# A change to a kernel

A Trainium2 kernel in raw Bass. Each change is traced through the code before it is run; then its result is given, and at the end why.

## The inputs

From the reference program:

~~~python
kernel_name = 'mk_prb_d1_jaxref_r4_950e2f'
_drawn_inputs = setup_inputs
def setup_inputs(seed: int=0):
    np.random.seed(seed)
    _w = jnp.asarray
    def _L0_attn_setup():
        import jax, jax.numpy as jnp
        import numpy as np
        B, S, E, H = (4, 512, 256, 16)
        HD = E // H
        key = jax.random.key(seed)
        ks = jax.random.split(key, 5)
        scale = 1.0 / np.sqrt(E)
        x = jax.random.normal(ks[0], (B, S, E), dtype=jnp.float32)
        Wqkv = jax.random.uniform(ks[1], (E, 3 * E), dtype=jnp.float32, minval=-scale, maxval=scale)
        bqkv = jax.random.uniform(ks[2], (3 * E,), dtype=jnp.float32, minval=-scale, maxval=scale)
        Wout = jax.random.uniform(ks[3], (E, E), dtype=jnp.float32, minval=-scale, maxval=scale)
        bout = jax.random.uniform(ks[4], (E,), dtype=jnp.float32, minval=-scale, maxval=scale)
        return {'x': x, 'Wqkv': Wqkv, 'bqkv': bqkv, 'Wout': Wout, 'bout': bout}
    _L0_attn_in = _L0_attn_setup()
    def _L0_ffn_setup():
        import jax, jax.numpy as jnp
        import numpy as np
        B, S, H, F, E = (4, 512, 256, 1024, 8)
        key = jax.random.key(seed)
        ks = jax.random.split(key, 8)
        s = 1.0 / np.sqrt(H)
        sf = 1.0 / np.sqrt(F)
        return {'x': jax.random.normal(ks[0], (B, S, H), jnp.float32), 'wr': jax.random.uniform(ks[1], (H, E), jnp.float32, -s, s), 'br': jax.random.uniform(ks[2], (E,), jnp.float32, -s, s), 'w1': jax.random.uniform(ks[3], (E, H, F), jnp.float32, -s, s), 'b1': jax.random.uniform(ks[4], (E, F), jnp.float32, -s, s), 'w2': jax.random.uniform(ks[5], (E, F, H), jnp.float32, -sf, sf), 'b2': jax.random.uniform(ks[6], (E, H), jnp.float32, -sf, sf)}
    _L0_ffn_in = _L0_ffn_setup()
    _d = {'L0_attn_x': _L0_attn_in['x'], 'L0_attn_Wqkv': _L0_attn_in['Wqkv'], 'L0_attn_bqkv': _L0_attn_in['bqkv'], 'L0_attn_Wout': _L0_attn_in['Wout'], 'L0_attn_bout': _L0_attn_in['bout'], 'L0_ffn_wr': _L0_ffn_in['wr'], 'L0_ffn_br': _L0_ffn_in['br'], 'L0_ffn_w1': _L0_ffn_in['w1'], 'L0_ffn_b1': _L0_ffn_in['b1'], 'L0_ffn_w2': _L0_ffn_in['w2'], 'L0_ffn_b2': _L0_ffn_in['b2']}
    _x0 = _d['L0_attn_x']
    _d['L0_attn_x'] = jax.random.normal(jax.random.fold_in(jax.random.key(seed), 1), (1, 4096, 256), dtype=_x0.dtype)
    del _x0
    return _d
def setup_inputs(seed=0):
    import zlib
    import numpy as np
    out = dict(_drawn_inputs(seed))
    spreads = {}
    factors = {'L0_attn_Wqkv': 6.394, 'L0_ffn_b1': 4.473, 'L0_ffn_b2': 3.143, 'L0_attn_bout': 3.301}
    for name, (base, spread) in spreads.items():
        noise = np.random.default_rng([zlib.crc32(name.encode()), seed]).standard_normal(out[name].shape)
        drawn = base * np.exp(spread * noise) if base else spread * noise
        out[name] = jnp.asarray(drawn.astype(out[name].dtype))
    for name, factor in factors.items():
        out[name] = (out[name] * factor).astype(out[name].dtype)
    return out
~~~

## The kernel

This version passes the check below. Parts that the changes do not touch are left out, as marked.

~~~python
import concourse.bass as bass
from concourse import mybir
from contextlib import ExitStack
F32 = mybir.dt.float32
BF16 = mybir.dt.bfloat16
I32 = mybir.dt.int32
ACT = mybir.ActivationFunctionType
ALU = mybir.AluOpType
X_AXIS = mybir.AxisListType.X
P = 128
S = 4096
E = 256
H = 16
D = E // H
KH = E // P
TILES = S // P
EPS = 1e-5
PARTS = 3
SPLIT_ROWS = 6 * D
SHIFT_ROWS = SPLIT_ROWS + PARTS
QB = 512
NQB = S // QB
UNITS = H * NQB
QT = QB // P
KT = S // P
KCHUNK = 1024
NKC = S // KCHUNK
CHUNKS = QT * NKC
ITEMS = CHUNKS + 1
BATCH = 8
NBATCH = KT // BATCH
PBUFS = 16
STBUFS = 3
VCOL = 32
KBUFS = 3
DMA = 16
QUERY_GROUPS = ((0, 3, 0), (3, 2, 1), (5, 1, 2))
KEY_GROUPS = ((0, 3, 0), (3, 2, 0), (5, 1, 0))
N_EXPERTS = 8
F = 1024
FT = F // P
RB = 256
RT = RB // P
BLOCKS = S // RB + N_EXPERTS - 1
SLOTS = BLOCKS * RB
COUNT_STEPS = S // RB
def wait(engine, sem, value):
    if not isinstance(value, int) or value > 0:
        engine.wait_ge(sem, value)
def wait_alone(engine, sem, value, turns):
    wait(engine, sem, value)
    engine.sem_inc(turns, 1)
def ring_base(step):
    return 0 if isinstance(step, int) and step == -2 else 33 + ITEMS * step
def build(nc, x, w_qk, w_vr, b_qk, b_vr, w_out, b_out, w1, b1, w2, b2,
          c_ident, c_identb, c_sel, c_before, c_ones, c_route, c_tokens, out):
    ctx = ExitStack()
    with ctx:
        def sb(name, shape, dtype=F32):
            return ctx.enter_context(nc.sbuf_tensor(name, shape, dtype))
        def sem(name):
            return ctx.enter_context(nc.semaphore(name))
        q_parts = nc.dram_tensor("q_parts", (H, PARTS, D, S), BF16).ap()
        k_parts = nc.dram_tensor("k_parts", (H, PARTS, D, S), BF16).ap()
        xn_rows = nc.dram_tensor("xn_rows", (S, E), F32).ap()
        slot_tokens = nc.dram_tensor("slot_tokens", (SLOTS, 1), I32).ap()
        y_rows = nc.dram_tensor("y_rows", (SLOTS, E), F32).ap()
        x_sb = sb("x_sb", [P, TILES, E])
# ... lines 69 to 88 left out
        before = sb("before", [P, P])
# ... lines 90 to 109 left out
        slot_tok = sb("slot_tok", [P, SLOTS // P], I32)
        gather_now = sb("gather_now", [P, 2, RT], I32)
        keys = sb("keys", [P, KBUFS * S], BF16)
        q_max = sb("q_max", [P, 2, QB], BF16)
        q_exp = sb("q_exp", [P, 2, QB], BF16)
        v_unit = sb("v_unit", [P, 2, KT, VCOL])
        pv_sb = sb("pv_sb", [P, QB])
        chunk_max = sb("chunk_max", [P, QT, NKC])
        neg_max = sb("neg_max", [P, 2, QT])
        rest = sb("rest", [P, 2, QT])
        max_parts = sb("max_parts", [P, PARTS * QT], BF16)
        max_rows = sb("max_rows", [PARTS * QT, 2, P], BF16)
        inv_sum = sb("inv_sum", [P, QT])
        wqk_sb = sb("wqk_sb", [P, KH, 2 * E])
        wvr_sb = sb("wvr_sb", [P, KH, E + N_EXPERTS])
        wout_sb = sb("wout_sb", [P, KH, E])
        bqk_sb = sb("bqk_sb", [P, 4])
        bvr_sb = sb("bvr_sb", [P, E + N_EXPERTS])
        bout_sb = sb("bout_sb", [P, E])
        ident = sb("ident", [P, P])
        identb = sb("identb", [P, P], BF16)
        sel = sb("sel", [P, D + 1])
        stats = sb("stats", [P, TILES, 6])
        mean_var = sb("mean_var", [P, TILES, 2])
        var_eps = sb("var_eps", [P, TILES])
        std = sb("std", [P, TILES])
        rstd = sb("rstd", [P, TILES])
        newton = sb("newton", [P, TILES])
        newton2 = sb("newton2", [P, TILES])
        qk_f32 = sb("qk_f32", [P, 2, 512])
        qk_rest = sb("qk_rest", [P, 2, 512])
        qk_stage = sb("qk_stage", [P, 2, PARTS, 512], BF16)
        scores = sb("scores", [P, KT, N_EXPERTS])
        oT = sb("oT", [P, 2, KH, P])
        ring = ctx.enter_context(nc.psum_tensor("ring", [P, 2, 2, 512], F32))
        st = ctx.enter_context(nc.psum_tensor("st", [P, STBUFS, 512], F32))
        pv = ctx.enter_context(nc.psum_tensor("pv", [P, 512], F32))
        def bank(n):
            return ring[:, n // 2, n % 2, :]
        x_loaded = [sem(f"x_loaded{c}") for c in range(4)]
        w_loaded = sem("w_loaded")
        vec = sem("vec")
        var_ready = sem("var_ready")
# ... lines 153 to 170 left out
        qe_loaded = [sem(f"qe_loaded{n}") for n in range(2)]
        ones_ready = sem("ones_ready")
        ring_full = sem("ring_full")
        ring_free = sem("ring_free")
        st_ready = sem("st_ready")
        exp_done = sem("exp_done")
        pv_done = sem("pv_done")
        pv_copied = sem("pv_copied")
        neg_ready = sem("neg_ready")
        pool_own = sem("pool_own")
        parts_ready = sem("parts_ready")
        inv_ready = sem("inv_ready")
        v_unit_ready = sem("v_unit_ready")
        bias_added = sem("bias_added")
        ot_ready = sem("ot_ready")
        ot_copied = sem("ot_copied")
        proj_ready = sem("proj_ready")
        proj_added = sem("proj_added")
        out_stored = sem("out_stored")
        xn_stored = sem("xn_stored")
        one_hot_ready = sem("one_hot_ready")
        ranks_ready = sem("ranks_ready")
        ranks_copied = sem("ranks_copied")
        slots_ready = sem("slots_ready")
        zeroed = sem("zeroed")
# ... lines 196 to 202 left out
        xgT_ready = sem("xgT_ready")
        xgT_copied = sem("xgT_copied")
        h_ready = sem("h_ready")
        gelu_done = sem("gelu_done")
        y_ready = sem("y_ready")
        y_copied = sem("y_copied")
        y_stored = [sem(f"y_stored{n}") for n in range(2)]
        y_back_ready = [sem(f"y_back_ready{c}") for c in range(4)]
        summed = sem("summed")
        xv = x.rearrange("(t p) e -> p t e", p=P)
        outv = out.rearrange("(t p) e -> p t e", p=P)
        CH = TILES // 4
        W_LOADS = 14
        W_BLOCK = 4 * DMA
        QK_LOADS = 3 * DMA
        QE_LOADS = 2 * QK_LOADS
        block = ctx.enter_context(nc.Block())
        @block.sync
        def _(sp):
            for c in range(4):
                sp.dma_start(x_sb[:, c * CH:(c + 1) * CH, :], xv[:, c * CH:(c + 1) * CH, :]).then_inc(x_loaded[c], 16)
            sp.dma_start(ident[:, :], c_ident).then_inc(w_loaded, 16)
            sp.dma_start(identb[:, :], c_identb).then_inc(w_loaded, 16)
            sp.dma_start(wvr_sb[:, :, :], w_vr.rearrange("(k p) n -> p k n", p=P)).then_inc(w_loaded, 16)
            sp.dma_start(bvr_sb[:, :], b_vr.partition_broadcast(P)).then_inc(w_loaded, 16)
            sp.dma_start(wqk_sb[:, :, :], w_qk.rearrange("(k p) n -> p k n", p=P)).then_inc(w_loaded, 16)
            sp.dma_start(bqk_sb[:, :], b_qk).then_inc(w_loaded, 16)
            sp.dma_start(sel[:, :], c_sel).then_inc(w_loaded, 16)
            sp.dma_start(wout_sb[:, :, :], w_out.rearrange("(k p) n -> p k n", p=P)).then_inc(w_loaded, 16)
            sp.dma_start(bout_sb[:, :], b_out.partition_broadcast(P)).then_inc(w_loaded, 16)
            sp.dma_start(before[:, :], c_before).then_inc(w_loaded, 16)
            sp.dma_start(ones[:, :], c_ones).then_inc(w_loaded, 16)
            sp.dma_start(route_c[:, :], c_route.partition_broadcast(P)).then_inc(w_loaded, 16)
            sp.dma_start(tokens[:, :], c_tokens).then_inc(w_loaded, 16)
            sp.dma_start(b1_all[:, :], b1).then_inc(w_loaded, 16)
            for c in range(4):
                sp.wait_ge(xn_ready, (c + 1) * CH)
                sp.dma_start(xn_rows.rearrange("(t p) e -> p t e", p=P)[:, c * CH:(c + 1) * CH, :],
                             xn[:, c * CH:(c + 1) * CH, :]).then_inc(xn_stored, 16)
            sp.wait_ge(zeroed, 1)
            sp.dma_start(slot_tokens.rearrange("(p c) o -> p (c o)", p=P), no_tokens[:, :]).then_inc(slots_zeroed, 16)
            def store_parts(nc_, mt):
                dst = (q_parts, q_parts, k_parts, k_parts)[mt]
                h0 = 8 * (mt % 2)
                wait_alone(sp, part3_ready, 4 * nc_ + mt + 1, sp_turns)
                for part in range(PARTS):
                    sp.dma_start(dst[h0:h0 + 8, part, :, bass.ds(nc_ * 512, 512)],
                                 qk_stage[:, mt % 2, part, :]).then_inc(stored[mt % 2], 16)
# ... lines 251 to 255 left out
            def load_keys(head, at, signal):
                for g, n, part in KEY_GROUPS:
                    sp.dma_start(keys[g * D:(g + n) * D, at:at + S],
                                 k_parts[head, part:part + n, :, :].rearrange("a d s -> (a d) s")).then_inc(signal, 16)
            def load_queries(unit, to, signal):
                src = q_parts[bass.ds((unit >> 3) & 15, 1), :, :, bass.ds((unit & 7) * QB, QB)]
                for g, n, part in QUERY_GROUPS:
                    one = src[:, part:part + 1, :, :].rearrange("h a d s -> (h a) d s")
                    sp.dma_start(to[g * D:(g + n) * D, :], one.to_broadcast([n, D, QB])).then_inc(signal, 16)
            load_keys(0, 0, k_first)
            load_queries(0, q_max[:, 0, :], qm_loaded[0])
            load_queries(1, q_max[:, 1, :], qm_loaded[1])
            load_keys(1, S, k_loaded)
            def step(i, t, keys_too=True, exp=True, ahead=True):
                s = 2 * i + t
                if keys_too:
                    wait_alone(sp, k_loaded, QK_LOADS + QK_LOADS * s, sp_turns)
                    wait_alone(sp, st_ready, KT * s, sp_turns)
                    eighth = (s & 7) * 512
                    slot = ((s >> 3) + 2) % KBUFS
                    for g, n, part in KEY_GROUPS:
                        sp.dma_start(keys[g * D:(g + n) * D, bass.ds(slot * S + eighth, 512)],
                                     k_parts[bass.ds(((s >> 3) + 2) & 15, 1), part:part + n, :, bass.ds(eighth, 512)]
                                     .rearrange("h a d s -> (h a d) s")).then_inc(k_loaded, 16)
                if exp:
                    wait_alone(sp, st_ready, KT * s, sp_turns)
                    load_queries(s + 1, q_exp[:, 1 - t, :], qe_loaded[1 - t])
                if ahead:
                    wait_alone(sp, ring_full, ring_base(s), sp_turns)
                    load_queries((s + 3) & 127, q_max[:, 1 - t, :], qm_loaded[1 - t])
                if exp:
                    at = CHUNKS // 2 if ahead or (isinstance(s, int) and s == -1) else 0
                    wait(sp, ring_free, ring_base(s) + at + 1)
                    for part in range(PARTS):
                        sp.dma_start(q_exp[SPLIT_ROWS + part:SPLIT_ROWS + part + 1, 1 - t, :]
                                     .rearrange("a (q c) -> a q c", q=QT),
                                     max_rows[part * QT:(part + 1) * QT, 1 - t, :]).then_inc(qe_loaded[1 - t], 16)
            wait(sp, ring_full, 16)
            load_queries(2, q_max[:, 0, :], qm_loaded[0])
# ... lines 295 to 301 left out
            sp.dma_start(slot_tok[:, :], slot_tokens.rearrange("(c p) o -> p (c o)", p=P),
                         allow_slow_non_contiguous=True).then_inc(slot_tok_loaded, 16)
            with sp.Fori(TILES + 2, 63) as i:
                step(i, 0)
# ... lines 306 to 309 left out
            def load_expert(b, t):
                e = sp.value_load(block_expert[0:1, bass.ds(b, 1)], min_val=0, max_val=N_EXPERTS - 1)
                sp.dma_start(w1_sb[:, t, :, :], w1[bass.ds(e, 1), :, :, :].rearrange("x p k f -> (x p) k f")).then_inc(w_ready[t], 16)
                sp.dma_start(w2_sb[:, t, :, :], w2[bass.ds(e, 1), :, :, :].rearrange("x p f e -> (x p) f e")).then_inc(w_ready[t], 16)
                sp.dma_start(b1_sb[:, t, :], b1_all[:, bass.ds(e * FT, FT)]).then_inc(w_ready[t], 16)
                sp.dma_start(b2_sb[:, t, :], b2[bass.ds(e, 1), :].rearrange("x e -> (x e)").partition_broadcast(P)).then_inc(w_ready[t], 16)
            def expert_step(b, t, load=True):
                wait_alone(sp, y_copied, b + 1, sp_turns)
                sp.dma_start(y_rows[bass.ds(b * RB, RB), :].rearrange("(r p) e -> p r e", p=P), y_sb[:, t, :, :]).then_inc(y_stored[t], 16)
                if load:
                    load_expert(b + 2, t)
# ... lines 321 to 334 left out
        def _(pe):
            pe.wait_ge(w_loaded, W_LOADS * 16)
            def value_tile(kt):
                wait(pe, tr_copied, kt // 2 + 1)
                wait(pe, v_copied, kt - 2)
                for k in range(KH):
                    last = nc.tensor.matmul(st[:, kt % STBUFS, 0:E + N_EXPERTS], xnT[:, k, kt * P:(kt + 1) * P],
                                            wvr_sb[:, k, :], start=(k == 0), stop=(k == KH - 1))
                last.then_inc(v_ready, 1)
            for n in range(TILES // 2):
                pe.wait_ge(xn_ready, 2 * n + 2)
                wait(pe, tr_copied, n - 3)
                for k in range(KH):
                    for u in range(2):
                        last = nc.tensor.transpose(bank(n % 4)[:, (2 * k + u) * P:(2 * k + u + 1) * P],
                                                   xn[:, 2 * n + u, k * P:(k + 1) * P], ident[:, :])
                last.then_inc(tr_ready, 1)
                if n:
                    value_tile(2 * n - 2)
# ... lines 354 to 356 left out
            def qk_item(c, mt):
                wait(pe, qk_copied, 4 * c + mt - 3)
                for k in range(KH):
                    last = nc.tensor.matmul(bank(mt), wqk_sb[:, k, mt * P:(mt + 1) * P],
                                            xnT[:, k, bass.ds(c * 512, 512)], start=(k == 0), stop=(k == KH - 1))
                last.then_inc(qk_ready, 1)
            for mt in range(4):
                qk_item(0, mt)
# ... lines 365 to 371 left out
            oh = one_hot[:, :, :].rearrange("p t e -> p (t e)")
            nc.tensor.matmul(pv[:, 0:KT * N_EXPERTS], before[:, :], oh, start=True, stop=True)
            nc.tensor.matmul(pv[:, KT * N_EXPERTS:], ones[:, :], oh, start=True, stop=True).then_inc(ranks_ready, 1)
            def max_chunk(s, t, c, n, par, key0):
                wait(pe, ring_free, n - 1)
                qt, kc = c // NKC, c % NKC
                for half in range(2):
                    last = nc.tensor.matmul(ring[:, par, half, :], q_max[0:SPLIT_ROWS, t, qt * P:(qt + 1) * P],
                                            keys[0:SPLIT_ROWS, bass.ds(key0 + kc * KCHUNK + half * 512, 512)],
                                            start=True, stop=True)
                last.then_inc(ring_full, 1)
            def aux(s, n, par, maxima, sums):
                wait(pe, ring_free, n - 1)
                if sums:
                    wait(pe, pv_copied, s)
                    for qt in range(QT):
                        last = nc.tensor.matmul(ring[:, par, 0, qt * VCOL:qt * VCOL + D + 1],
                                                pv_sb[:, qt * P:(qt + 1) * P], sel[:, :], start=True, stop=True)
                if maxima:
                    wait(pe, parts_ready, s + 2)
                    last = nc.tensor.transpose(ring[:, par, 1, :].bitcast(BF16)[0:PARTS * QT, 0:P],
                                               max_parts[:, :], identb[:, :])
                last.then_inc(ring_full, 1)
            def pv_batch(s, t, b):
                wait(pe, exp_done, KT * s + BATCH * (b + 1))
                if b == 0:
                    wait(pe, ranks_copied, 1)
                    wait(pe, pv_copied, s)
                    wait(pe, v_unit_ready, s + 1)
                for j in range(BATCH * b, BATCH * (b + 1)):
                    c = 32 * (j % 4)
                    last = nc.tensor.matmul(pv[c:c + VCOL, :], v_unit[:, t, j, :], probs[:, j % PBUFS, :],
                                            start=(j < 4), stop=(j >= KT - 4))
                last.then_inc(pv_done, 1)
            def step(i, t, maxima=True, exp=True, prev=True, aux_max=True, aux_sum=True, base=None):
                s = 2 * i + t
                base = ring_base(s) if base is None else base
                has_aux = aux_max or aux_sum
                if maxima:
                    wait(pe, qm_loaded[t], QK_LOADS * (i + 2))
                    wait(pe, k_first, QK_LOADS)
                    wait(pe, k_loaded, QK_LOADS if isinstance(s, int) and s < 2 else QK_LOADS * s)
                    max_keys = (((s + 2) >> 3) % KBUFS) * S
                if exp:
                    exp_keys = ((s >> 3) % KBUFS) * S
                    wait(pe, qe_loaded[t], QE_LOADS * (i + 1))
                k = 0
                first = (base % 2) if isinstance(base, int) else (1 + t) % 2
                for j in range(KT):
                    if exp:
                        if j == 0:
                            wait(pe, exp_done, KT * s - 1)
                        elif j == 1:
                            wait(pe, exp_done, KT * s)
                        elif j > 2:
                            wait(pe, exp_done, KT * s + j - 2)
                        nc.tensor.matmul(st[:, j % STBUFS, :], keys[0:SHIFT_ROWS, bass.ds(exp_keys + j * P, P)],
                                         q_exp[0:SHIFT_ROWS, t, :], start=True, stop=True).then_inc(st_ready, 1)
                    if j == 16 and has_aux:
                        aux(s, base + k, (first + k) % 2, aux_max, aux_sum)
                        k += 1
                    if maxima and j % 2 == 1:
                        max_chunk(s, t, j // 2, base + k, (first + k) % 2, max_keys)
                        k += 1
                    if j == 4 and prev:
                        pv_batch(s - 1, 1 - t, NBATCH - 1)
                    if j in (12, 20, 28) and exp:
                        pv_batch(s, t, (j - 12) // BATCH)
            step(-1, 0, exp=False, prev=False, aux_max=False, aux_sum=False)
            step(-1, 1, exp=False, prev=False, aux_sum=False)
            step(0, 0, prev=False, aux_sum=False)
            step(0, 1)
            with pe.Fori(1, 63) as i:
                step(i, 0)
                step(i, 1)
            END = ring_base(126)
            step(63, 0, maxima=False)
            step(63, 1, maxima=False, aux_max=False, base=END + 1)
            pv_batch(127, 1, NBATCH - 1)
            aux(128, END + 2, END % 2, False, True)
            def project(n):
                wait(pe, ot_copied, n + 1)
                wait(pe, proj_added, n - 1)
                for k in range(KH):
                    last = nc.tensor.matmul(bank(2 + n % 2)[:, 0:E], oT[:, n % 2, k, :], wout_sb[:, k, :],
                                            start=(k == 0), stop=(k == KH - 1))
                last.then_inc(proj_ready, 1)
            for n in range(TILES):
                wait(pe, ot_copied, n - 1)
                if n == 0:
                    pe.wait_ge(ring_free, END + 3)
                for k in range(KH):
                    last = nc.tensor.transpose(bank(n % 2)[:, k * P:(k + 1) * P], attn_out[:, n, k * P:(k + 1) * P], ident[:, :])
                last.then_inc(ot_ready, 1)
                if n:
                    project(n - 1)
            project(TILES - 1)
            def turn_block(b, t, i):
                wait(pe, gathered[t], RT * DMA * (i + 1))
                wait(pe, xgT_copied, b)
                for k in range(KH):
                    for r in range(RT):
                        last = nc.tensor.transpose(st[:, 0, (k * RT + r) * P:(k * RT + r + 1) * P],
                                                   xg[:, t, r, k * P:(k + 1) * P], ident[:, :])
                last.then_inc(xgT_ready, 1)
            def hidden(b, t, i):
                wait(pe, xgT_copied, b + 1)
                wait(pe, w_ready[t], W_BLOCK * (i + 1))
                for f in range(FT):
                    if f % 2 == 0:
                        wait(pe, gelu_done, (FT // 2) * (b - 1) + f // 2 + 1)
                    for k in range(KH):
                        last = nc.tensor.matmul(bank(f // 2)[:, (f % 2) * RB:(f % 2 + 1) * RB], w1_sb[:, t, k, f * P:(f + 1) * P],
                                                xgT[:, t, k, :], start=(k == 0), stop=(k == KH - 1))
                    if f % 2:
                        last.then_inc(h_ready, 1)
            def output(b, t):
                wait(pe, gelu_done, (FT // 2) * (b + 1))
                wait(pe, y_copied, b - 1)
                for r in range(RT):
                    for f in range(FT):
                        last = nc.tensor.matmul(st[:, 1 + t, r * E:(r + 1) * E], hT[:, t, f, r * P:(r + 1) * P],
                                                w2_sb[:, t, f, :], start=(f == 0), stop=(f == FT - 1))
                last.then_inc(y_ready, 1)
            def expert_step(i, t, ahead=True):
                b = 2 * i + t
                hidden(b, t, i)
                if ahead:
                    turn_block(b + 1, 1 - t, i + t)
                output(b, t)
# ... lines 502 to 510 left out
        def _(act):
            for c in range(4):
                act.wait_ge(var_ready, c + 1)
                nc.scalar.activation(std[:, c * CH:(c + 1) * CH], var_eps[:, c * CH:(c + 1) * CH], ACT.Sqrt).then_inc(std_ready, 1)
            for n in range(TILES // 2):
                act.wait_ge(tr_ready, n + 1)
                nc.scalar.activation(xnT[:, :, n * 2 * P:(n + 1) * 2 * P],
                                     bank(n % 4).rearrange("p (k s) -> p k s", k=KH), ACT.Copy).then_inc(tr_copied, 1)
            def qk_item(c, mt):
                n = 4 * c + mt
                wait(act, qk_ready, n + 1)
                wait(act, rest_ready, n - 1)
                nc.scalar.activation(qk_f32[:, mt % 2, :], bank(mt), ACT.Identity, bias=bqk_sb[:, mt:mt + 1]).then_inc(qk_f32_ready, 1)
                wait(act, stored[mt % 2], 16 * PARTS * (2 * c + mt // 2))
                nc.scalar.activation(qk_stage[:, mt % 2, 0, :], bank(mt), ACT.Identity, bias=bqk_sb[:, mt:mt + 1]).then_inc(qk_copied, 1)
            act.wait_ge(w_loaded, W_LOADS * 16)
            for mt in range(4):
                qk_item(0, mt)
            with act.Fori(1, S // 512) as c:
                for mt in range(4):
                    qk_item(c, mt)
            def copy_pv(s):
                wait(act, pv_done, NBATCH * s)
                if not (isinstance(s, int) and s < 2):
                    wait(act, ring_full, ring_base(s) - 8 if not (isinstance(s, int) and s > 126) else ring_base(126) + s - 126)
                nc.scalar.activation(pv_sb[:, :], pv[:, :], ACT.Copy).then_inc(pv_copied, 1)
            def step(i, t, prev=True):
                s = 2 * i + t
                for j in range(KT):
                    wait(act, st_ready, KT * s + j + 1)
                    wait(act, pv_done, NBATCH * s + j // BATCH - 1)
                    nc.scalar.activation(probs[:, j % PBUFS, :], st[:, j % STBUFS, :], ACT.Exp, scale=0.25).then_inc(exp_done, 1)
                    if j == 7 and prev:
                        copy_pv(s)
            step(0, 0, prev=False)
            step(0, 1)
            with act.Fori(1, 63) as i:
                step(i, 0)
                step(i, 1)
            step(63, 0)
            step(63, 1)
            copy_pv(128)
            for n in range(TILES):
                act.wait_ge(ot_ready, n + 1)
                wait(act, proj_ready, n - 1)
                nc.scalar.activation(oT[:, n % 2, :, :].rearrange("p k s -> p (k s)"), bank(n % 2)[:, 0:KH * P], ACT.Copy).then_inc(ot_copied, 1)
            def expert_step(i, t):
                b = 2 * i + t
                wait(act, w_ready[t], W_BLOCK * (i + 1))
                wait(act, y_ready, b - 1)
                for f in range(FT):
                    if f % 2 == 0:
                        wait(act, h_ready, (FT // 2) * b + f // 2 + 1)
                    ins = nc.scalar.activation(hT[:, t, f, :], bank(f // 2)[:, (f % 2) * RB:(f % 2 + 1) * RB],
                                               ACT.Gelu, bias=b1_sb[:, t, f:f + 1])
                    if f % 2:
                        ins.then_inc(gelu_done, 1)
            expert_step(0, 0)
            expert_step(0, 1)
            with act.Fori(1, BLOCKS // 2) as i:
                expert_step(i, 0)
                expert_step(i, 1)
            expert_step(BLOCKS // 2, 0)
        @block.vector
        def _(dve):
            count = [0]
            def chained(ins):
                count[0] += 1
                ins.then_inc(vec, 1)
                dve.wait_ge(vec, count[0])
            def normalise(c):
                lo, hi = c * CH, (c + 1) * CH
                dve.wait_ge(std_ready, c + 1)
                chained(nc.vector.reciprocal(rstd[:, lo:hi], std[:, lo:hi]))
                chained(nc.vector.tensor_tensor(newton[:, lo:hi], rstd[:, lo:hi], rstd[:, lo:hi], ALU.mult))
                chained(nc.vector.tensor_tensor(newton2[:, lo:hi], newton[:, lo:hi], var_eps[:, lo:hi], ALU.mult))
                chained(nc.vector.tensor_scalar(newton[:, lo:hi], newton2[:, lo:hi], -0.5, 1.5, ALU.mult, ALU.add))
                chained(nc.vector.tensor_tensor(std[:, lo:hi], rstd[:, lo:hi], newton[:, lo:hi], ALU.mult))
                for n in range(lo, hi):
                    nc.vector.tensor_scalar(xn[:, n, :], x_sb[:, n, :], mean_var[:, n, 0:1], std[:, n:n + 1],
                                            ALU.subtract, ALU.mult).then_inc(xn_ready, 1)
            for c in range(4):
                lo, hi = c * CH, (c + 1) * CH
# ... lines 594 to 603 left out
                dve.wait_ge(vec, count[0])
                nc.vector.tensor_scalar(var_eps[:, lo:hi], mean_var[:, lo:hi, 1], EPS, None, ALU.add).then_inc(var_ready, 1)
                if c:
                    normalise(c - 1)
            normalise(3)
            dve.wait_ge(w_loaded, W_LOADS * 16)
            for kt in range(TILES):
                dve.wait_ge(v_ready, kt + 1)
                b = st[:, kt % STBUFS, :]
                nc.vector.tensor_tensor(v_all[:, :, kt, :], b[:, 0:E].rearrange("p (h d) -> p h d", h=H),
                                        bvr_sb[:, 0:E].rearrange("p (h d) -> p h d", h=H), ALU.add)
                nc.vector.tensor_tensor(scores[:, kt, :], b[:, E:E + N_EXPERTS], bvr_sb[:, E:E + N_EXPERTS], ALU.add).then_inc(v_copied, 1)
            def over_experts(a):
                return a.unsqueeze(2).to_broadcast([P, a.shape[1], N_EXPERTS])
            def over_rows(a, n):
                return a.unsqueeze(1).to_broadcast([P, n, N_EXPERTS])
            dve.wait_ge(v_copied, TILES)
            chained(nc.vector.tensor_reduce(top[:, :], scores[:, :, :], axis=X_AXIS, op=ALU.max))
            chained(nc.vector.tensor_tensor(scan[:, 0, :, :], scores[:, :, :], over_experts(top[:, :]), ALU.is_equal))
            chained(nc.vector.tensor_tensor(scan[:, 1, :, :], scan[:, 0, :, :], over_rows(first_wins, KT), ALU.mult))
            chained(nc.vector.tensor_reduce(top[:, :], scan[:, 1, :, :], axis=X_AXIS, op=ALU.max))
            nc.vector.tensor_tensor(one_hot[:, :, :], over_rows(first_wins, KT), over_experts(top[:, :]), ALU.is_equal).then_inc(one_hot_ready, 1)
            def qk_item(c, mt):
                n = 4 * c + mt
                wait(dve, qk_f32_ready, n + 1)
                wait(dve, qk_copied, n + 1)
                wait(dve, part3_ready, n - 1)
                nc.vector.tensor_tensor(qk_rest[:, mt % 2, :], qk_f32[:, mt % 2, :], qk_stage[:, mt % 2, 0, :], ALU.subtract).then_inc(rest_ready, 1)
                wait(dve, rest_ready, n + 1)
                nc.vector.tensor_copy(qk_stage[:, mt % 2, 1, :], qk_rest[:, mt % 2, :]).then_inc(part2_ready, 1)
            for mt in range(4):
                qk_item(0, mt)
            with dve.Fori(1, S // 512) as c:
                for mt in range(4):
                    qk_item(c, mt)
            def max_chunk(c, n, par):
                wait(dve, ring_full, n + 1)
                nc.vector.tensor_reduce(chunk_max[:, c // NKC, c % NKC:c % NKC + 1], ring[:, par, :, :].rearrange("p a b -> p (a b)"),
                                        axis=X_AXIS, op=ALU.max).then_inc(ring_free, 1)
            def aux(s, t, n, par, maxima, sums):
                wait(dve, ring_full, n + 1)
                if maxima:
                    w = 1 - t
                    wait(dve, qe_loaded[w], QE_LOADS * ((s + 1) >> 1))
                    last = nc.vector.tensor_copy(max_rows[:, w, :], ring[:, par, 1, :].bitcast(BF16)[0:PARTS * QT, 0:P])
                if sums:
                    o = ring[:, par, 0, 0:QT * VCOL].rearrange("p (q v) -> p q v", q=QT)
                    wait(dve, ring_free, n)
                    nc.vector.reciprocal(inv_sum[:, :], o[:, :, D]).then_inc(inv_ready, 1)
                    wait(dve, inv_ready, s)
                    if isinstance(s, int) and s == 1:
                        dve.wait_ge(xn_stored, 4 * 16)
                    u = s - 1
                    last = nc.vector.tensor_tensor(attn_out[:, bass.ds((u & 7) * QT, QT), bass.ds(((u >> 3) & 15) * D, D)],
                                                   o[:, :, 0:D], inv_sum[:, :].unsqueeze(2).to_broadcast([P, QT, D]), ALU.mult)
                last.then_inc(ring_free, 1)
            def step(i, t, aux_max=True, aux_sum=True):
                s = 2 * i + t
                base = ring_base(s)
                first = (base % 2) if isinstance(base, int) else (1 + t) % 2
                k = 0
                wait(dve, neg_ready, s + 2)
                for c in range(CHUNKS):
                    if c == CHUNKS // 2 and (aux_max or aux_sum):
                        aux(s, t, base + k, (first + k) % 2, aux_max, aux_sum)
                        k += 1
                    max_chunk(c, base + k, (first + k) % 2)
                    k += 1
                wait(dve, ring_free, base + k)
                nc.vector.tensor_reduce(neg_max[:, t, :], chunk_max[:, :, :], axis=X_AXIS, op=ALU.max, negate=True).then_inc(neg_ready, 1)
            def route():
                rank, total = ranks[:, 0, :, :], ranks[:, 1, :, :]
                src = total
                for n, shift in enumerate((1, 2, 4, 8, 16)):
                    dst = scan[:, n % 2, :, :]
                    chained(nc.vector.tensor_copy(dst[:, 0:shift, :], src[:, 0:shift, :]))
                    chained(nc.vector.tensor_tensor(dst[:, shift:, :], src[:, shift:, :], src[:, 0:KT - shift, :], ALU.add))
                    src = dst
                counts = src[:, KT - 1, :]
                chained(nc.vector.tensor_tensor(over[:, :, :], counts.unsqueeze(2).to_broadcast([P, N_EXPERTS, COUNT_STEPS]), count_step, ALU.is_gt))
                chained(nc.vector.tensor_reduce(blocks[:, :], over[:, :, :], axis=X_AXIS, op=ALU.add))
                bsrc = blocks[:, :]
                for n, shift in enumerate((1, 2, 4)):
                    bdst = block_end[:, n % 2, :]
                    chained(nc.vector.tensor_copy(bdst[:, 0:shift], bsrc[:, 0:shift]))
                    chained(nc.vector.tensor_tensor(bdst[:, shift:], bsrc[:, shift:], bsrc[:, 0:N_EXPERTS - shift], ALU.add))
                    bsrc = bdst
                chained(nc.vector.tensor_tensor(block_cmp[:, :, :], over_experts(block_no), over_rows(bsrc, BLOCKS), ALU.is_ge))
# ... lines 692 to 713 left out
            END = ring_base(126)
# ... lines 715 to 718 left out
            for n in range(TILES):
                dve.wait_ge(proj_ready, n + 1)
                nc.vector.tensor_tensor(x_sb[:, n, :], bank(2 + n % 2)[:, 0:E], x_sb[:, n, :], ALU.add).then_inc(proj_added, 1)
            def turned(b, t):
                wait(dve, xgT_ready, b + 1)
                wait(dve, h_ready, (FT // 2) * (b - 1))
                nc.vector.tensor_copy(xgT[:, t, :, :].rearrange("p k r -> p (k r)"), st[:, 0, :]).then_inc(xgT_copied, 1)
            def expert_step(i, t, ahead=True):
                b = 2 * i + t
                if ahead:
                    turned(b + 1, 1 - t)
                wait(dve, y_stored[t], DMA * i)
                wait(dve, w_ready[t], W_BLOCK * (i + 1))
                wait(dve, y_ready, b + 1)
                nc.vector.tensor_tensor(y_sb[:, t, :, :], st[:, 1 + t, :].rearrange("p (r e) -> p r e", r=RT),
                                        b2_sb[:, t, :].unsqueeze(1).to_broadcast([P, RT, E]), ALU.add).then_inc(y_copied, 1)
            turned(0, 0)
            expert_step(0, 0)
# ... lines 737 to 741 left out
            for n in range(TILES):
                dve.wait_ge(y_back_ready[n // CH], 16 * CH)
                nc.vector.tensor_tensor(x_sb[:, n, :], x_sb[:, n, :], y_back[:, n, :], ALU.add).then_inc(summed, 1)
        @block.gpsimd
        def _(pool):
# ... lines 747 to 751 left out
            pool.wait_ge(ones_ready, 2)
            nc.gpsimd.memset(v_unit[:, :, :, D + 1:VCOL], 0.0).then_inc(ones_ready, 1)
            def qk_item(c, mt):
                n = 4 * c + mt
                wait(pool, part2_ready, n + 1)
                nc.gpsimd.tensor_tensor(qk_stage[:, mt % 2, 2, :], qk_rest[:, mt % 2, :], qk_stage[:, mt % 2, 1, :], ALU.subtract).then_inc(part3_ready, 1)
# ... lines 758 to 760 left out
            pool.wait_ge(xn_ready, TILES)
            pool.wait_ge(w_loaded, W_LOADS * 16)
            def values(u, to):
                wait_alone(pool, pv_done, NBATCH * (u - 1), pool_turns)
                nc.gpsimd.tensor_copy(v_unit[:, to, :, 0:D], v_all[:, bass.ds((u >> 3) & 15, 1), :, :].rearrange("p h k d -> p (h k) d")).then_inc(v_unit_ready, 1)
            def step(i, t):
                u = 2 * i + t + 1
                wait_alone(pool, neg_ready, u + 1, pool_turns)
                nm = neg_max[:, 1 - t, :]
                p = [max_parts[:, n * QT:(n + 1) * QT] for n in range(PARTS)]
                nc.gpsimd.tensor_copy(p[0], nm).then_inc(pool_own, 1)
                wait(pool, pool_own, 3 * u + 1)
                nc.gpsimd.tensor_tensor(rest[:, 0, :], nm, p[0], ALU.subtract).then_inc(pool_own, 1)
                wait_alone(pool, pool_own, 3 * u + 2, pool_turns)
                nc.gpsimd.tensor_copy(p[1], rest[:, 0, :]).then_inc(pool_own, 1)
                wait(pool, pool_own, 3 * u + 3)
                nc.gpsimd.tensor_tensor(p[2], rest[:, 0, :], p[1], ALU.subtract).then_inc(parts_ready, 1)
                values(u, 1 - t)
# ... lines 779 to 784 left out
            with pool.Fori(1, TILES + 1) as i:
# ... lines 786 to 793 left out
                tile_n = x_sb[:, bass.ds(i - 1, 1), :].rearrange("p n e -> p (n e)")
                nc.gpsimd.tensor_tensor(tile_n, tile_n, bout_sb[:, :], ALU.add).then_inc(bias_added, 1)
            with pool.Fori(TILES + 1, 63) as i:
                step(i, 0)
                step(i, 1)
            step(63, 0)
            def gather(i, t):
                b = 2 * i + t
                wait_alone(pool, xgT_ready, b - 1, pool_turns)
                wait_alone(pool, gathered[t], RT * DMA * i, pool_turns)
                nc.gpsimd.tensor_copy(gather_now[:, t, :], slot_tok[:, bass.ds(b * RT, RT)]).then_inc(gather_ready, 1)
                wait_alone(pool, gather_ready, b + 1, pool_turns)
                for r in range(RT):
                    nc.gpsimd.indirect_dma_start(out=xg[:, t, r, :], out_offset=None, in_=xn_rows,
                                                 in_offset=bass.IndirectOffsetOnAxis(ap=gather_now[:, t, r:r + 1], axis=0)).then_inc(gathered[t], 16)
            pool.wait_ge(slot_tok_loaded, 16)
            pool.wait_ge(pv_done, NBATCH * UNITS)
            gather(0, 0)
            gather(0, 1)
# ... lines 813 to 816 left out
            pool.wait_ge(y_stored[0], DMA * (BLOCKS // 2 + 1))
            pool.wait_ge(y_stored[1], DMA * (BLOCKS // 2))
            for n in range(TILES):
                nc.gpsimd.indirect_dma_start(out=y_back[:, n, :], out_offset=None, in_=y_rows,
                                             in_offset=bass.IndirectOffsetOnAxis(ap=slots[:, n:n + 1], axis=0)).then_inc(y_back_ready[n // CH], 16)
def kernel(**inputs):
    import numpy as np
    import concourse.bacc as bacc
    from concourse.bass_utils import run_bass_kernel_spmd
    a = {n: np.asarray(v) for n, v in inputs.items()}
    wqkv = a["L0_attn_Wqkv"].reshape(E, H, 3, D)
    bqkv = a["L0_attn_bqkv"].reshape(H, 3, D)
    sel = np.zeros((P, D + 1), np.float32)
    for p in range(P):
        if p % VCOL <= D:
            sel[p, p % VCOL] = 1
    import ml_dtypes
    arrays = {
        "x": a["L0_attn_x"].reshape(S, E),
        "w_qk": np.concatenate([wqkv[:, :, n, :].reshape(E, E) for n in (0, 1)], axis=1),
        "w_vr": np.concatenate([wqkv[:, :, 2, :].reshape(E, E), a["L0_ffn_wr"]], axis=1),
        "b_qk": np.ascontiguousarray(np.concatenate([bqkv[:, n, :].reshape(E) for n in (0, 1)]).reshape(4, P).T),
        "b_vr": np.concatenate([bqkv[:, 2, :].reshape(E), a["L0_ffn_br"]]),
        "w_out": a["L0_attn_Wout"],
        "b_out": a["L0_attn_bout"],
        "w1": a["L0_ffn_w1"].reshape(N_EXPERTS, KH, P, F).transpose(0, 2, 1, 3),
        "b1": a["L0_ffn_b1"].reshape(N_EXPERTS * FT, P).T,
        "w2": a["L0_ffn_w2"].reshape(N_EXPERTS, FT, P, E).transpose(0, 2, 1, 3),
        "b2": a["L0_ffn_b2"],
        "c_ident": np.eye(P, dtype=np.float32),
        "c_identb": np.eye(P, dtype=ml_dtypes.bfloat16),
        "c_sel": sel,
        "c_before": np.triu(np.ones((P, P), np.float32), 1),
        "c_ones": np.ones((P, P), np.float32),
        "c_route": np.concatenate([np.tile(RB * np.arange(COUNT_STEPS), N_EXPERTS), N_EXPERTS - np.arange(N_EXPERTS),
                                   np.arange(BLOCKS)]).astype(np.float32),
        "c_tokens": np.arange(S, dtype=np.int32).reshape(TILES, P).T,
    }
    arrays = {n: np.ascontiguousarray(v) for n, v in arrays.items()}
    nc = bacc.Bacc("TRN2", target_bir_lowering=False, num_devices=1)
    args = [nc.dram_tensor(n, v.shape, mybir.dt.from_np(v.dtype), kind="ExternalInput").ap() for n, v in arrays.items()]
    out = nc.dram_tensor("out", (S, E), F32, kind="ExternalOutput").ap()
    build(nc, *args, out)
    r = run_bass_kernel_spmd(nc, [arrays], core_ids=[0])
    return r.results[0]["out"].reshape(1, S, E)
~~~

## The check

Each version is built for the chip and then run in the instruction-level simulator with its race detector on. The run must end, and the outputs must be finite and agree with the reference within bounds. A version can fail by a data race, a semaphore race, a deadlock, NaN or inf, wrong values, a read of memory that it has not written, or a refusal by the build. The simulator fills memory that was never written with NaN and refuses most reads of bytes that still belong to an earlier tile.

## Change 1, to the kernel above

~~~diff
--- before.py
+++ after.py
@@ -27,8 +27,10 @@
 NKC = S // KCHUNK
 CHUNKS = QT * NKC
 ITEMS = CHUNKS + 1
-BATCH = 8
+BATCH = 4
 NBATCH = KT // BATCH
+PV_LAG = 2
+LATE = 1 + (PV_LAG - 1) // BATCH
 PBUFS = 16
 STBUFS = 3
 VCOL = 32
@@ -53,7 +55,7 @@
 def ring_base(step):
     return 0 if isinstance(step, int) and step == -2 else 33 + ITEMS * step
 def build(nc, x, w_qk, w_vr, b_qk, b_vr, w_out, b_out, w1, b1, w2, b2,
-          c_ident, c_identb, c_sel, c_before, c_ones, c_route, c_tokens, out):
+          c_ident, c_identb, c_before, c_ones, c_route, c_tokens, out):
     ctx = ExitStack()
     with ctx:
         def sb(name, shape, dtype=F32):
@@ -119,6 +121,7 @@
         rest = sb("rest", [P, 2, QT])
         max_parts = sb("max_parts", [P, PARTS * QT], BF16)
         max_rows = sb("max_rows", [PARTS * QT, 2, P], BF16)
+        o_sum = sb("o_sum", [P, QT, D + 1])
         inv_sum = sb("inv_sum", [P, QT])
         wqk_sb = sb("wqk_sb", [P, KH, 2 * E])
         wvr_sb = sb("wvr_sb", [P, KH, E + N_EXPERTS])
@@ -128,7 +131,6 @@
         bout_sb = sb("bout_sb", [P, E])
         ident = sb("ident", [P, P])
         identb = sb("identb", [P, P], BF16)
-        sel = sb("sel", [P, D + 1])
         stats = sb("stats", [P, TILES, 6])
         mean_var = sb("mean_var", [P, TILES, 2])
         var_eps = sb("var_eps", [P, TILES])
@@ -180,6 +182,7 @@
         pool_own = sem("pool_own")
         parts_ready = sem("parts_ready")
         inv_ready = sem("inv_ready")
+        o_ready = sem("o_ready")
         v_unit_ready = sem("v_unit_ready")
         bias_added = sem("bias_added")
         ot_ready = sem("ot_ready")
@@ -212,7 +215,7 @@
         xv = x.rearrange("(t p) e -> p t e", p=P)
         outv = out.rearrange("(t p) e -> p t e", p=P)
         CH = TILES // 4
-        W_LOADS = 14
+        W_LOADS = 13
         W_BLOCK = 4 * DMA
         QK_LOADS = 3 * DMA
         QE_LOADS = 2 * QK_LOADS
@@ -227,7 +230,6 @@
             sp.dma_start(bvr_sb[:, :], b_vr.partition_broadcast(P)).then_inc(w_loaded, 16)
             sp.dma_start(wqk_sb[:, :, :], w_qk.rearrange("(k p) n -> p k n", p=P)).then_inc(w_loaded, 16)
             sp.dma_start(bqk_sb[:, :], b_qk).then_inc(w_loaded, 16)
-            sp.dma_start(sel[:, :], c_sel).then_inc(w_loaded, 16)
             sp.dma_start(wout_sb[:, :, :], w_out.rearrange("(k p) n -> p k n", p=P)).then_inc(w_loaded, 16)
             sp.dma_start(bout_sb[:, :], b_out.partition_broadcast(P)).then_inc(w_loaded, 16)
             sp.dma_start(before[:, :], c_before).then_inc(w_loaded, 16)
@@ -385,8 +387,8 @@
                 if sums:
                     wait(pe, pv_copied, s)
                     for qt in range(QT):
-                        last = nc.tensor.matmul(ring[:, par, 0, qt * VCOL:qt * VCOL + D + 1],
-                                                pv_sb[:, qt * P:(qt + 1) * P], sel[:, :], start=True, stop=True)
+                        last = nc.tensor.transpose(ring[:, par, 0, qt * P:(qt + 1) * P],
+                                                   pv_sb[:, qt * P:(qt + 1) * P], ident[:, :])
                 if maxima:
                     wait(pe, parts_ready, s + 2)
                     last = nc.tensor.transpose(ring[:, par, 1, :].bitcast(BF16)[0:PARTS * QT, 0:P],
@@ -433,10 +435,12 @@
                     if maxima and j % 2 == 1:
                         max_chunk(s, t, j // 2, base + k, (first + k) % 2, max_keys)
                         k += 1
-                    if j == 4 and prev:
-                        pv_batch(s - 1, 1 - t, NBATCH - 1)
-                    if j in (12, 20, 28) and exp:
-                        pv_batch(s, t, (j - 12) // BATCH)
+                    if j % BATCH == PV_LAG % BATCH:
+                        b = (j - PV_LAG) // BATCH - 1
+                        if b >= 0 and exp:
+                            pv_batch(s, t, b)
+                        if b < 0 and prev:
+                            pv_batch(s - 1, 1 - t, NBATCH + b)
             step(-1, 0, exp=False, prev=False, aux_max=False, aux_sum=False)
             step(-1, 1, exp=False, prev=False, aux_sum=False)
             step(0, 0, prev=False, aux_sum=False)
@@ -447,7 +451,8 @@
             END = ring_base(126)
             step(63, 0, maxima=False)
             step(63, 1, maxima=False, aux_max=False, base=END + 1)
-            pv_batch(127, 1, NBATCH - 1)
+            for b in range(NBATCH - LATE, NBATCH):
+                pv_batch(127, 1, b)
             aux(128, END + 2, END % 2, False, True)
             def project(n):
                 wait(pe, ot_copied, n + 1)
@@ -538,7 +543,7 @@
                 s = 2 * i + t
                 for j in range(KT):
                     wait(act, st_ready, KT * s + j + 1)
-                    wait(act, pv_done, NBATCH * s + j // BATCH - 1)
+                    wait(act, pv_done, NBATCH * s + j // BATCH + 1 - PBUFS // BATCH)
                     nc.scalar.activation(probs[:, j % PBUFS, :], st[:, j % STBUFS, :], ACT.Exp, scale=0.25).then_inc(exp_done, 1)
                     if j == 7 and prev:
                         copy_pv(s)
@@ -647,15 +652,17 @@
                     wait(dve, qe_loaded[w], QE_LOADS * ((s + 1) >> 1))
                     last = nc.vector.tensor_copy(max_rows[:, w, :], ring[:, par, 1, :].bitcast(BF16)[0:PARTS * QT, 0:P])
                 if sums:
-                    o = ring[:, par, 0, 0:QT * VCOL].rearrange("p (q v) -> p q v", q=QT)
+                    o = ring[:, par, 0, :].rearrange("p (q g v) -> p q v g", q=QT, g=P // VCOL)[:, :, 0:D + 1, :]
                     wait(dve, ring_free, n)
-                    nc.vector.reciprocal(inv_sum[:, :], o[:, :, D]).then_inc(inv_ready, 1)
+                    nc.vector.tensor_reduce(o_sum[:, :, :], o, axis=X_AXIS, op=ALU.add).then_inc(o_ready, 1)
+                    wait(dve, o_ready, s)
+                    nc.vector.reciprocal(inv_sum[:, :], o_sum[:, :, D]).then_inc(inv_ready, 1)
                     wait(dve, inv_ready, s)
                     if isinstance(s, int) and s == 1:
                         dve.wait_ge(xn_stored, 4 * 16)
                     u = s - 1
                     last = nc.vector.tensor_tensor(attn_out[:, bass.ds((u & 7) * QT, QT), bass.ds(((u >> 3) & 15) * D, D)],
-                                                   o[:, :, 0:D], inv_sum[:, :].unsqueeze(2).to_broadcast([P, QT, D]), ALU.mult)
+                                                   o_sum[:, :, 0:D], inv_sum[:, :].unsqueeze(2).to_broadcast([P, QT, D]), ALU.mult)
                 last.then_inc(ring_free, 1)
             def step(i, t, aux_max=True, aux_sum=True):
                 s = 2 * i + t
@@ -826,10 +833,6 @@
     a = {n: np.asarray(v) for n, v in inputs.items()}
     wqkv = a["L0_attn_Wqkv"].reshape(E, H, 3, D)
     bqkv = a["L0_attn_bqkv"].reshape(H, 3, D)
-    sel = np.zeros((P, D + 1), np.float32)
-    for p in range(P):
-        if p % VCOL <= D:
-            sel[p, p % VCOL] = 1
     import ml_dtypes
     arrays = {
         "x": a["L0_attn_x"].reshape(S, E),
@@ -845,7 +848,6 @@
         "b2": a["L0_ffn_b2"],
         "c_ident": np.eye(P, dtype=np.float32),
         "c_identb": np.eye(P, dtype=ml_dtypes.bfloat16),
-        "c_sel": sel,
         "c_before": np.triu(np.ones((P, P), np.float32), 1),
         "c_ones": np.ones((P, P), np.float32),
         "c_route": np.concatenate([np.tile(RB * np.arange(COUNT_STEPS), N_EXPERTS), N_EXPERTS - np.arange(N_EXPERTS),
~~~

### Trace

1. Hunks in order.
- Constants: `BATCH` 8→4, so `NBATCH` = 8; `PV_LAG` = 2; `LATE` = 1 + 1//4 = 1.
- Signature, `sel` buffer, its DMA and host array removed; `W_LOADS` 14→13 (`w_loaded`).
- New SBUF `o_sum` [128, 4, 17] fp32; new semaphore `o_ready`.
- PE `aux`: matmul with `sel` replaced by four transposes of `pv_sb` into `ring[:, par, 0, qt*128:(qt+1)*128]`.
- PE `step`: new placement of `pv_batch` (`pv`, `probs`, `exp_done`, `pv_done`, `pv_copied`).
- PE tail: loop over the late batches.
- ACT `step`: new `pv_done` count before writing `probs`.
- DVE `aux`: 4-D view of `ring`, `tensor_reduce` into `o_sum`, then reciprocal and multiply read `o_sum`.

2. Loads. The remaining `w_loaded` DMAs are ident, identb, wvr, bvr, wqk, bqk, wout, bout, before, ones, route_c, tokens, b1_all: 13, so the wait value 208 is the full count. Signature and `arrays` drop `c_sel` at the same position, so positional arguments line up.

3. PE placement. `j % 4 == 2` gives j = 2, 6, ..., 30 and b = (j-2)//4 - 1 = -1, 0, ..., 6. At j=2 with `prev`: `pv_batch(s-1, 1-t, 7)`. The tail `range(7, 8)` issues batch 7 of unit 127. Each unit gets batches 0..7 once, in order, so `pv_done` reaches 8(s+1) after unit s; it ends at 1024 = `NBATCH * UNITS`, which the pool's wait uses. With `exp=False, prev=False` nothing is issued. The flags `start=(j < 4)` fall wholly in batch 0, one per quadrant c = 0, 32, 64, 96, and `stop` falls in batch 7.

4. Is the `probs` slot free when ACT overwrites it? ACT waits `pv_done >= 8s + j//4 - 3`. Global tile g = 32s + j reuses the slot of g-16, read in global batch g//4 - 4, complete at count g//4 - 3. For s=0: j=0..15 give at most 0, skipped, first use. j=16 gives 1: batch 0 read slots 0..3. For s=5, j=0: 37, global batch 36 is unit 4 batch 4, tiles 16..19, slots 0..3. For s=127, j=31: 1020, batch 1019 is unit 127 batch 3, tiles 12..15, slot 15. The count is exact. Inside `Fori`, s ≥ 2, so the value is positive.

5. Does PE read `probs` after ACT writes it? `wait(pe, exp_done, KT*s + BATCH*(b+1))`: b=0 needs 32s+4, tiles 0..3; b=7 needs 32(s+1). Every tile of the batch is counted.

6. Can PE and ACT block each other? ACT copies `pv` after Exp j=7: `if j == 7 and prev: copy_pv(s)`, unchanged. PE waits in batch 0:
`wait(pe, pv_copied, s)`
Batch 0 was issued at j=12 before; it is now issued at j=6. `pv_copied` counts: `step(0, 0, prev=False)` makes no copy; `copy_pv(1)` in step 1 makes it 1; in general `copy_pv(s)` makes it s. So `pv_batch(s, t, 0)` needs `copy_pv(s)` itself.
- s=0: value 0, wait skipped. Unit 0 runs; at j=6 PE needs `exp_done` ≥ 4, `ranks_copied` ≥ 1 and `v_unit_ready` ≥ 1.
- s=1: PE at j=2 issues `pv_batch(0, 0, 7)`, needing `exp_done` ≥ 32, which ACT supplies from unit 0. `pv_done` = 8. At j=6 PE has issued score matmuls j=0..6 of unit 1, so `st_ready` reaches 32+7 = 39. It then enters `pv_batch(1, 1, 0)`: `exp_done` ≥ 36 is met, then `pv_copied` ≥ 1.
- ACT in step 1: j=6 waits `st_ready` ≥ 39, met. j=7 waits `wait(act, st_ready, KT*s + j + 1)` = 40. `copy_pv(1)` follows the Exp of j=7 in ACT's program.
- The 40th `st_ready` increment sits on the j=7 score matmul, which comes after the j=6 `pv_batch` in PE's program, behind the `pv_copied` wait.

Does any other instruction raise either semaphore? In the printed lines `pv_copied` is incremented only in `copy_pv`, and `st_ready` only by the score matmul. ACT's attention sequence is printed whole, from `step(0, 0, prev=False)` to `copy_pv(128)`, and PE's as well. The Trainium skill, "PSUM — Partial Sum Buffer", states that ScalarE's queue is strict FIFO and that matmuls start and complete in program order, so neither engine passes its blocked instruction. PE holds at `pv_copied` 0 < 1, ACT at `st_ready` 39 < 40. With the old j=12 the matmul j=7 was issued before the wait, which is why the earlier version ran. The cycle is certain on every schedule.

7. Does something fail before that point? Step 1, j=6 is preceded by `aux` calls only with `aux_sum=False` on PE (steps -1 and 0); the first sums come at j=16 of step 1, never reached. Unit 0: ACT j=16 needs `pv_done` ≥ 1, issued at PE j=6; j=28 needs 4, batch 3 at PE j=18; step 1 j=0..3 needs 5 and j=4..7 needs 6, issued at j=22 and 26 of step 0. All are reachable. Batch 0 of unit 0 now needs `ranks_copied` at j=6 rather than j=12; the line that increments it and the DVE call order (route, lines 692–713) are left out, as are the pool's first `values` calls. If that stalled earlier, the kind of failure would be the same hang.

8. Build legality of the new instructions. The transpose takes fp32 `pv_sb[:, 128 cols]` with fp32 `ident` and writes 128 fp32 columns within one bank; TensorE writes PSUM, dtype kept. The reduce reads one PSUM input, view [128, 4, 17, 4] with steps 128, 1, 32, three free dims within the 512 columns of one partition row, and writes fp32 SBUF. `o_sum` adds 272 bytes per partition and `sel` frees 68; growth is small. Whether the builder takes a strided innermost reduce axis, the Trainium skill does not say; nothing printed forbids it by partition or alignment rule.

9. DVE sums, not reached but checked. After the transpose, column qt·128 + g·32 + v holds quadrant g's value v for query row p; summing over g equals the old `sel` product. All 128 partitions of `pv` are written by the four quadrant matmuls with `VCOL` = 32, so `pv_sb` is fully written. `o_ready` rises once per sums call from s=1, so `wait(dve, o_ready, s)` orders the reciprocal after the reduce; `inv_ready` ≥ s then orders the multiply. The next reduce overwrites `o_sum` only after `wait(dve, ring_free, n)`, which counts the earlier multiply's increment. This part is sound.

10. Other `NBATCH` users. `copy_pv` waits `pv_done` ≥ 8s, all of unit s-1. Pool `values` waits 8(u-1), all of unit u-2, the last reader of that `v_unit` slot. Both scale properly.

11. Weighing. Counts in steps 2–5, 9 and 10 hold. The one fault is step 6: in unit 1 PE waits for `pv_copied` ≥ 1 before issuing the matmul that ACT needs to reach `copy_pv(1)`. It is certain, and no printed access before it is unordered. A build refusal of the reduce view is a remote alternative. The forecast is a deadlock at step s=1, with PE at j=6 and ACT at j=7.

Verdict before the run: it deadlocks (chance of passing: 2 in 100).

### Result

The version deadlocked.

~~~text
DeadlockException: Deadlock detected!
simulate(): machine quiescent with 10 timeline(s) still parked — deadlock:
  Core 0: PE waits for ACT, ACT waits for PE.
  The program has branches, so an instruction said to be still to come may never run.
  Core 0: PE is stuck at I-1467 (EventSemaphore, just before kernel.py:405): pv_copied (Sem135) is 0 and must be >= 1. ACT I-3602 (Activation, kernel.py:541) would add 1, but comes 2 instructions after I-3599, where ACT is stuck; 5 more instructions would add to it.
  Core 0: ACT is stuck at I-3599 (EventSemaphore, just before kernel.py:547): st_ready (Sem132) is 39 and must be >= 40. PE I-1473 (Matmult, kernel.py:430) would add 1, but comes 5 instructions after I-1467, where PE is stuck; 152 more instructions would add to it.
  Core 0: SP is stuck at I-203 (DMACopy, kernel.py:292): ring_free (Sem131) is 53 and must be >= 59. DVE I-4904 (TensorReduce, kernel.py:646) would add 1, but DVE is stuck at it; 50 more instructions would add to it.
  Core 0: PL is stuck at I-5503 (EventSemaphore, just after kernel.py:772): slots_ready (Sem152) is 0 and must be >= 1. DVE I-4998 (TensorCopy, kernel.py:709) would add 1, but comes 48 instructions after I-4904,
~~~

## Trying a fix

Step 6 found this cycle: PE I-1467 sees `pv_copied` 0 of 1, while ACT I-3599 sees `st_ready` 39 of 40. A repair must put `copy_pv(s)` before any Exp beyond j=6. Moving the copy on ACT keeps `BATCH` and `PV_LAG`.

~~~diff
--- before.py
+++ after.py
@@ -546,5 +546,5 @@
                     wait(act, pv_done, NBATCH * s + j // BATCH + 1 - PBUFS // BATCH)
                     nc.scalar.activation(probs[:, j % PBUFS, :], st[:, j % STBUFS, :], ACT.Exp, scale=0.25).then_inc(exp_done, 1)
-                    if j == 7 and prev:
+                    if j == BATCH + PV_LAG - 1 and prev:
                         copy_pv(s)
             step(0, 0, prev=False)
~~~

The copy now follows Exp j=5, whose score matmul precedes `pv_batch(s, t, 0)` at j=6. Its own wait, `pv_done` at 8s, is met by the batch at j=2, and its `ring_full` count by the aux item of step s-1. All waits guarding `pv` and `pv_sb` stay. Remaining risks are the strided reduce view's execution, the new sums and left-out lines; the counts printed agree, so a pass is likely. Chance of passing: 88 in 100.

The patched version passed the check.

The run confirms that moving the copy cures the cycle, and that the reduce view and the new sums work in the simulator; the patched version was not run on a chip. "A repair must put `copy_pv(s)` before any Exp beyond j=6" is too strong: issuing batch 0 after the score matmul j=7 on PE would also break the cycle. All parts of the change stay; Exps j=6 and j=7 now queue behind the copy's waits.

## Why change 1 failed

The rule comes from the code: an engine must not wait for an increment that its producer can reach only after an instruction placed behind that wait. Before the change, batch 0 at j=12 protected these lines, because the score matmul j=7 was already issued.

A chip would hang too: the waits are unsatisfiable on every schedule, a cause named in the Trainium skill, "Debugging Trainium Hangs".

The trace in hindsight. Step 6 decided it, and both semaphores stood at the values that it derived. Step 7 left the `ranks_copied` increment and the first `values` calls open as left-out lines; the run reached unit 1, so unit 0 got past them. Step 8's doubt about the strided reduce view is settled: the build accepted it and the patched version ran it. Step 9's count of `o_ready` from s=1 rested partly on left-out DVE calls; the failing run never reached the sums, and the patched version ran them, in the simulator only.

To carry over. When a change moves a waiting instruction earlier in one engine's loop, find the loop index at which the other engine makes the awaited increment, and check that nothing that engine waits for up to there depends on an instruction placed behind the moved wait.
